# Two residual graph-attention layers with layer normalization over a shared adjacency matrix

A Trainium2 kernel in Tile, and a series of changes to it. Each change is traced through the code, then its result is given.

For each of 8 batches the kernel loads `x1`, transposes it on TensorE, projects it to `v` and to the source and destination scores, and runs two head groups of four heads over 16 row tiles. Each row tile builds masked scores on VectorE, exponentiates them on ScalarE with a row sum in `den`, transposes the probabilities through `mm` PSUM tiles and accumulates in an `acc` bank. The log-mask is built once, in batch 0 and head group 0, stored in `lmask_d`, and reloaded afterwards. The second layer forms `h1t`, `h2t` and `h3`, then runs `scores` one row ahead of `values`, which stores each normalized row tile to `out`. Tile derives every semaphore from the tile accesses, and each tag shares a fixed number of slots.

## The reference

~~~python
import numpy as np
import jax
import jax.numpy as jnp
def _softmax(x, axis=-1):
    return jax.nn.softmax(x, axis=axis)
def _gelu(x):
    return jax.nn.gelu(x, approximate=True)
def _silu(x):
    return jax.nn.silu(x)
def _sigmoid(x):
    return jax.nn.sigmoid(x)
def _layernorm(x, axis=-1, eps=1e-5):
    m = jnp.mean(x, axis=axis, keepdims=True)
    v = jnp.var(x, axis=axis, keepdims=True)
    return (x - m) / jnp.sqrt(v + eps)
def _scatter_add(tgt, idx, src, axis=0):
    return tgt.at[idx].add(src)
def _segment_sum(src, seg, n):
    return jax.ops.segment_sum(src, seg, n)
kernel_name = 'mk_adj_resnorm_d2_adj_256_488ef4'
def setup_inputs(seed: int = 0):
    np.random.seed(seed)
    _w = jnp.asarray
    def _rec_inputs():
        import jax
        import jax.numpy as jnp
        _gk = jax.random.key(seed)
        x = -0.000929 + 1 * jax.random.normal(jax.random.fold_in(_gk, 1), (8, 2048, 256), jnp.float32)
        _w = (1.0 + jnp.arange(2048, dtype=jnp.float32)) ** -0.5
        _w = _w / _w.mean()
        _pij = jnp.clip(0.015625 * _w[:, None] * _w[None, :], 0.0, 1.0)
        _a = jax.random.uniform(jax.random.fold_in(_gk, 2), (2048, 2048)) < _pij
        _a = jnp.logical_or(_a, jnp.eye(2048, dtype=bool))
        adj = _a.astype(jnp.int32)
        return x, adj
    x, adj = _rec_inputs()
    def _L0_gnn_setup():
        import jax, jax.numpy as jnp
        import numpy as np
        ALPHA = 0.2
        EPS = 1e-06
        key = jax.random.key(seed)
        ks = jax.random.split(key, 8)
        B, N, D, H = (2, 2048, 256, 8)
        dh = D // H
        x = jax.random.normal(ks[0], (B, N, D), dtype=jnp.float32)
        adj = jax.random.randint(ks[1], (N, N), 0, 2, dtype=jnp.int32)
        adj = jnp.maximum(adj, jnp.eye(N, dtype=jnp.int32))
        p = jax.random.uniform(ks[2], (B, N, N), dtype=jnp.float32)
        prior = p / jnp.sum(p, axis=-1, keepdims=True)
        W = jax.random.normal(ks[3], (H, D, dh), dtype=jnp.float32) * (1.0 / np.sqrt(D))
        a_src = jax.random.normal(ks[4], (H, dh), dtype=jnp.float32) * (1.0 / np.sqrt(dh))
        a_dst = jax.random.normal(ks[5], (H, dh), dtype=jnp.float32) * (1.0 / np.sqrt(dh))
        beta_tilde = jnp.ones((), dtype=jnp.float32)
        W_out = jax.random.normal(ks[6], (D, D), dtype=jnp.float32) * (1.0 / np.sqrt(D))
        return {'x': x, 'adj': adj, 'prior': prior, 'W': W, 'a_src': a_src, 'a_dst': a_dst, 'beta_tilde': beta_tilde, 'W_out': W_out}
    _L0_gnn_all = _L0_gnn_setup()
    _L0_gnn_in = {k: v for k, v in _L0_gnn_all.items() if k in ('W', 'a_src', 'a_dst', 'beta_tilde', 'W_out', )}
    del _L0_gnn_all
    def _L1_gnn_setup():
        import jax, jax.numpy as jnp
        import numpy as np
        ALPHA = 0.2
        NEG_INF = -1000000000000.0
        key = jax.random.key(seed)
        k1, k2, k3, k4, k5 = jax.random.split(key, 5)
        B, N, C_in, C_out = (8, 2048, 256, 256)
        inp = jax.random.normal(k1, (B, N, C_in), dtype=jnp.float32)
        adj = jax.random.randint(k2, (N, N), 0, 2, dtype=jnp.int32)
        limit = 1.414 * np.sqrt(6.0 / (C_in + C_out))
        W1 = jax.random.uniform(k3, (C_in, C_out), jnp.float32, -limit, limit)
        W2 = jax.random.uniform(k4, (C_in, C_out), jnp.float32, -limit, limit)
        W3 = jax.random.uniform(k5, (C_in, C_out), jnp.float32, -limit, limit)
        return {'inp': inp, 'adj': adj, 'W1': W1, 'W2': W2, 'W3': W3}
    _L1_gnn_all = _L1_gnn_setup()
    _L1_gnn_in = {k: v for k, v in _L1_gnn_all.items() if k in ('W1', 'W2', 'W3', )}
    del _L1_gnn_all
    return {
        "x": x,
        "adj": adj,
        "L0_gnn_W": _L0_gnn_in["W"],
        "L0_gnn_a_src": _L0_gnn_in["a_src"],
        "L0_gnn_a_dst": _L0_gnn_in["a_dst"],
        "L0_gnn_beta_tilde": _L0_gnn_in["beta_tilde"],
        "L0_gnn_W_out": _L0_gnn_in["W_out"],
        "L1_gnn_W1": _L1_gnn_in["W1"],
        "L1_gnn_W2": _L1_gnn_in["W2"],
        "L1_gnn_W3": _L1_gnn_in["W3"],
    }
def reference(x, adj, L0_gnn_W, L0_gnn_a_src, L0_gnn_a_dst, L0_gnn_beta_tilde, L0_gnn_W_out, L1_gnn_W1, L1_gnn_W2, L1_gnn_W3):
    import jax
    import jax.numpy as jnp
    def _L0_gnn_ref(x, adj, prior, W, a_src, a_dst, beta_tilde, W_out):
        import jax, jax.numpy as jnp
        import numpy as np
        ALPHA = 0.2
        EPS = 1e-06
        B, N, D = x.shape
        x_proj = jnp.einsum('bnd,hdf->bhnf', x, W)
        e_src = jnp.einsum('bhnf,hf->bhn', x_proj, a_src)
        e_dst = jnp.einsum('bhnf,hf->bhn', x_proj, a_dst)
        e = jax.nn.leaky_relu(e_src[..., :, None] + e_dst[..., None, :], ALPHA)
        beta = jax.nn.softplus(beta_tilde)
        e = e + (beta * jnp.log(prior + EPS))[:, None, :, :]
        neg_inf = jnp.finfo(e.dtype).min
        e = jnp.where(adj[None, None, :, :] > 0, e, neg_inf)
        attn = jax.nn.softmax(e, axis=-1)
        h = jnp.einsum('bhij,bhjf->bhif', attn, x_proj)
        h = h.transpose(0, 2, 1, 3).reshape(B, N, D)
        return h @ W_out.T
    def _L1_gnn_ref(inp, adj, W1, W2, W3):
        import jax, jax.numpy as jnp
        import numpy as np
        ALPHA = 0.2
        NEG_INF = -1000000000000.0
        h1 = jnp.einsum('bnc,cd->bnd', inp, W1)
        h2 = jnp.einsum('bnc,cd->bnd', inp, W2)
        h3 = jnp.einsum('bnc,cd->bnd', inp, W3)
        e = jnp.einsum('bnd,bmd->bnm', h1, h2)
        e = jax.nn.leaky_relu(e, ALPHA)
        e = jnp.where(adj[None, :, :] > 0, e, NEG_INF)
        attention = jax.nn.softmax(e, axis=-1)
        h_prime = jnp.einsum('bnm,bmd->bnd', attention, h3)
        return jax.nn.relu(h_prime)
    x = _layernorm(x + _L0_gnn_ref(x, adj, adj[None], L0_gnn_W, L0_gnn_a_src, L0_gnn_a_dst, L0_gnn_beta_tilde, L0_gnn_W_out), axis=-1)
    x = _layernorm(x + _L1_gnn_ref(x, adj, L1_gnn_W1, L1_gnn_W2, L1_gnn_W3), axis=-1)
    return x
~~~

## The kernel

This version passes the check below.

~~~python
from contextlib import ExitStack
import concourse.bass as bass
import concourse.tile as tile
from concourse import mybir
from concourse.bass import ds, ts
from concourse.masks import make_identity
from concourse._compat import with_exitstack
F32 = mybir.dt.float32
I32 = mybir.dt.int32
AF = mybir.ActivationFunctionType
ALU = mybir.AluOpType
AX = mybir.AxisListType
PSUM = bass.MemoryType.PSUM
DRAM = bass.MemoryType.DRAM
P = 128
ALPHA = 0.2
PRIOR_EPS = 1e-6
LN_EPS = 1e-5
FMAX = 3.4028234663852886e38
@with_exitstack
def kernel_body(
    ctx: ExitStack,
    tc: tile.TileContext,
    x: bass.AP,
    adj: bass.AP,
    w_proj: bass.AP,
    a_src: bass.AP,
    a_dst: bass.AP,
    beta_tilde: bass.AP,
    w_out: bass.AP,
    w1: bass.AP,
    w2: bass.AP,
    w3: bass.AP,
    out: bass.AP,
):
    nc = tc.nc
    B, N, D = x.shape
    H, _, DH = w_proj.shape
    NT = N // P
    KC = D // P
    HG = P // DH
    NG = H // HG
    HALF = 1024
    NH = N // HALF
    BK = 512
    JP = HALF // (HG * P)
    JT = HALF // P
    const = ctx.enter_context(tc.tile_pool(name="const", bufs=1))
    dram = ctx.enter_context(tc.tile_pool(name="dram", bufs=1, space=DRAM))
    big = ctx.enter_context(tc.tile_pool(name="big", bufs=6))
    rows = ctx.enter_context(tc.tile_pool(name="rows", bufs=1))
    lpool = ctx.enter_context(tc.tile_pool(name="lpool", bufs=2))
    probs = ctx.enter_context(tc.tile_pool(name="probs", bufs=8))
    ptp = ctx.enter_context(tc.tile_pool(name="ptp", bufs=2))
    small = ctx.enter_context(tc.tile_pool(name="small", bufs=3))
    ps = ctx.enter_context(tc.tile_pool(name="ps", bufs=3, space=PSUM))
    pacc = ctx.enter_context(tc.tile_pool(name="pacc", bufs=2, space=PSUM))
    def mm_tile(name):
        return ps.tile([P, HALF], F32, tag="mm", name=name)
    def acc_tile(name):
        return pacc.tile([P, BK], F32, tag="acc", name=name)
    def big_tile(name):
        return big.tile([P, 2 * N], F32, tag="big", name=name)
    ident = const.tile([P, P], F32)
    make_identity(nc, ident)
    eps_prior = const.tile([P, 1], F32)
    nc.vector.memset(eps_prior, PRIOR_EPS)
    minus_half = const.tile([P, 1], F32)
    nc.vector.memset(minus_half, -0.5)
    beta = const.tile([P, 4], F32)
    nc.sync.dma_start(beta[:, 0:1], bass.AP(tensor=beta_tilde.tensor, offset=beta_tilde.offset, ap=[[0, P], [1, 1]]))
    nc.vector.scalar_tensor_tensor(beta[:, 1:2], beta[:, 0:1], -1.0, beta[:, 0:1], ALU.mult, ALU.min)
    nc.scalar.activation(beta[:, 1:2], beta[:, 1:2], AF.Exp)
    nc.scalar.activation(beta[:, 2:3], beta[:, 1:2], AF.Ln, bias=1.0)
    nc.vector.scalar_tensor_tensor(beta[:, 3:4], beta[:, 0:1], 0.0, beta[:, 2:3], ALU.max, ALU.add)
    beta_c = beta[:, 3:4]
    wp = const.tile([P, KC, D + H], F32)
    wd = const.tile([P, KC, H], F32)
    for kc in range(KC):
        nc.sync.dma_start(
            wp[:, kc, 0:D].rearrange("p (h f) -> p h f", h=H),
            w_proj[:, kc * P:(kc + 1) * P, :].rearrange("h p f -> p h f"),
        )
    for a, dst in ((a_src, wp[:, :, D:D + H]), (a_dst, wd)):
        a_bc = probs.tile([P, D], F32, tag="probs", name="a_bc")
        nc.sync.dma_start(a_bc, bass.AP(tensor=a.tensor, offset=a.offset, ap=[[0, P], [1, D]]))
        for kc in range(KC):
            wa = probs.tile([P, D], F32, tag="probs", name="wa")
            nc.vector.tensor_mul(wa, wp[:, kc, 0:D], a_bc)
            nc.vector.tensor_reduce(dst[:, kc, :], wa.rearrange("p (h f) -> p h f", h=H), AX.X, ALU.add)
    wot = const.tile([P, KC, D], F32)
    wo = probs.tile([P, KC, D], F32, tag="probs", name="wo")
    nc.sync.dma_start(wo, w_out.rearrange("(k p) c -> p k c", p=P))
    for kc in range(KC):
        t = mm_tile("wo_t")
        for o in range(KC):
            nc.tensor.transpose(t[:, ts(o, P)], wo[:, o, ts(kc, P)], ident)
        nc.vector.tensor_copy(wot[:, kc, :], t[:, 0:D])
    w123 = []
    for i, w in enumerate((w1, w2, w3)):
        t = const.tile([P, KC, D], F32, name=f"w{i + 1}s")
        nc.sync.dma_start(t, w.rearrange("(k p) d -> p k d", p=P))
        w123.append(t)
    lmask_d = dram.tile([N, N], F32, name="lmask_d")
    def make_lmask(it):
        a = probs.tile([P, N], I32, tag="probs", name="adj_t")
        nc.sync.dma_start(a, adj[ts(it, P), :])
        l = lpool.tile([P, N], F32, tag="l", name="l")
        pen = probs.tile([P, N], F32, tag="probs", name="pen")
        nc.vector.tensor_scalar(l, a, 0.0, None, ALU.max)
        nc.vector.tensor_scalar(pen, a, 0.0, -FMAX, ALU.is_le, ALU.mult)
        nc.scalar.activation(l, l, AF.Ln, bias=eps_prior)
        nc.vector.scalar_tensor_tensor(l, l, beta_c, pen, ALU.mult, ALU.add)
        nc.gpsimd.dma_start(lmask_d[ts(it, P), :], l)
        return l
    def load_lmask(it):
        l = lpool.tile([P, N], F32, tag="l", name="l")
        nc.sync.dma_start(l, lmask_d[ts(it, P), :])
        return l
    def transpose_rows(src, name):
        flat = big_tile(name)
        dst = flat.rearrange("p (k n) -> p k n", k=KC)
        for kc in range(KC):
            for g in range(NH):
                t = mm_tile("tr")
                for j in range(JT):
                    nc.tensor.transpose(t[:, ts(j, P)], src[:, g * JT + j, ts(kc, P)], ident)
                nc.scalar.copy(dst[:, kc, ts(g, HALF)], t)
        return dst
    def layer_norm(dst, z):
        st = small.tile([P, nc.vector.BN_STATS_DIM], F32, name="st", bufs=2)
        nc.vector.bn_stats(st, z)
        mv = small.tile([P, nc.vector.BN_AGGR_DIM], F32, name="mv", bufs=2)
        nc.vector.bn_aggr(mv, st)
        rstd = small.tile([P, 2], F32, name="rstd", bufs=2)
        nc.gpsimd.tensor_scalar_add(rstd[:, 0:1], mv[:, 1:2], LN_EPS)
        nc.gpsimd.tensor_tensor(rstd[:, 1:2], rstd[:, 0:1], minus_half, ALU.pow)
        nc.vector.tensor_scalar(dst, z, mv[:, 0:1], rstd[:, 1:2], ALU.subtract, ALU.mult)
    for b in range(B):
        x1 = big_tile("x1").rearrange("p (t d) -> p t d", d=D)
        xb = x[b].rearrange("(t p) d -> p t d", p=P)
        for g in range(4):
            nc.sync.dma_start(x1[:, ts(g, NT // 4), :], xb[:, ts(g, NT // 4), :])
        xt = transpose_rows(x1, "xt")
        v = big_tile("v").rearrange("p (t d) -> p t d", d=D)
        es = small.tile([P, NT, H], F32, name="es", bufs=2)
        for g in range(NT // 2):
            t = mm_tile("proj").rearrange("p (k c) -> p k c", k=2)
            for k in range(2):
                for kc in range(KC):
                    nc.tensor.matmul(t[:, k, 0:D + H], xt[:, kc, ts(2 * g + k, P)], wp[:, kc, :],
                                     start=(kc == 0), stop=(kc == KC - 1))
            nc.scalar.copy(v[:, ts(g, 2), :], t[:, :, 0:D])
            nc.vector.tensor_scalar(es[:, ts(g, 2), :], t[:, :, D:D + H], 1.0 - ALPHA, None, ALU.mult)
        ed_t = rows.tile([H, N], F32, name="ed_t")
        for g in range(NH):
            t = mm_tile("edt")
            for c in range(HALF // BK):
                for kc in range(KC):
                    nc.tensor.matmul(t[0:H, ts(c, BK)], wd[:, kc, :], xt[:, kc, ds(g * HALF + c * BK, BK)],
                                     start=(kc == 0), stop=(kc == KC - 1))
            nc.vector.tensor_copy(ed_t[:, ts(g, HALF)], t[0:H, :])
        for hg in range(NG):
            eds = []
            for h in range(HG):
                ed = big_tile("ed").rearrange("p (s n) -> p s n", s=2)
                for g in range(NH):
                    t = mm_tile("edb")
                    for c in range(HALF // BK):
                        nc.tensor.matmul(
                            t[:, ts(c, BK)],
                            ident[0:H, hg * HG + h:hg * HG + h + 1].to_broadcast([H, P]),
                            ed_t[:, ds(g * HALF + c * BK, BK)],
                            start=True, stop=True,
                        )
                    nc.scalar.copy(ed[:, 0, ts(g, HALF)], t)
                    nc.vector.tensor_scalar(ed[:, 1, ts(g, HALF)], t, ALPHA, None, ALU.mult)
                eds.append(ed)
            for it in range(NT):
                l = make_lmask(it) if b == 0 and hg == 0 else load_lmask(it)
                neg = small.tile([P, HG], F32, tag="neg", name="neg")
                den = small.tile([P, HG], F32, tag="den", name="den")
                pr = []
                for h in range(HG):
                    p = probs.tile([P, N], F32, tag="probs", name="p")
                    hh = hg * HG + h
                    nc.vector.scalar_tensor_tensor(p, eds[h][:, 0, :], es[:, it, hh:hh + 1], eds[h][:, 1, :],
                                                   ALU.add, ALU.max)
                    nc.vector.tensor_tensor_reduce(p, p, l, -1.0, FMAX, ALU.add, ALU.min, neg[:, h:h + 1])
                    nc.scalar.activation(p, p, AF.Exp, bias=neg[:, h:h + 1], scale=-1.0,
                                         accum_out=den[:, h:h + 1])
                    pr.append(p)
                acc = acc_tile("acc0")
                for jp in range(NT // JP):
                    t = mm_tile("pt").rearrange("p (j h i) -> p j h i", j=JP, h=HG)
                    for k in range(JP):
                        for h in range(HG):
                            nc.tensor.transpose(t[:, k, h, :], pr[h][:, ts(jp * JP + k, P)], ident)
                    pt = ptp.tile([P, JP, HG, P], F32, tag="pt", name="pt_s")
                    nc.scalar.copy(pt, t)
                    for k in range(JP):
                        j = jp * JP + k
                        for h in range(HG):
                            hh = hg * HG + h
                            nc.tensor.matmul(acc[h * DH:(h + 1) * DH, 0:P], v[:, j, ts(hh, DH)], pt[:, k, h, :],
                                             start=(j == 0), stop=(j == NT - 1))
                rec = small.tile([P, HG, DH], F32, name="rec", bufs=1)
                nc.vector.reciprocal(rec, den.unsqueeze(2).to_broadcast([P, HG, DH]))
                rt = mm_tile("rt")
                nc.tensor.transpose(rt[:, 0:P], rec.rearrange("p h f -> p (h f)"), ident)
                rts = small.tile([P, P], F32, name="rts", bufs=1)
                nc.scalar.copy(rts, rt[:, 0:P])
                ht = small.tile([P, P], F32, name="ht", bufs=1)
                nc.vector.tensor_mul(ht, acc[:, 0:P], rts)
                y = mm_tile("y")
                nc.tensor.matmul(y[:, 0:D], ht, wot[:, hg, :], start=True, stop=True)
                nc.vector.tensor_add(x1[:, it, :], y[:, 0:D], x1[:, it, :])
                if hg == NG - 1:
                    layer_norm(x1[:, it, :], x1[:, it, :])
        x1t = transpose_rows(x1, "x1t")
        hts = []
        for i in range(2):
            ht = big_tile(f"h{i + 1}t").rearrange("p (k n) -> p k n", k=KC)
            for dc in range(KC):
                for g in range(NH):
                    t = mm_tile("h12")
                    for c in range(HALF // BK):
                        for kc in range(KC):
                            nc.tensor.matmul(t[:, ts(c, BK)], w123[i][:, kc, ts(dc, P)],
                                             x1t[:, kc, ds(g * HALF + c * BK, BK)],
                                             start=(kc == 0), stop=(kc == KC - 1))
                    (nc.scalar.copy if g % 2 else nc.vector.tensor_copy)(ht[:, dc, ts(g, HALF)], t)
            hts.append(ht)
        h1t, h2t = hts
        h3 = big_tile("h3").rearrange("p (t d) -> p t d", d=D)
        TB = HALF // D
        for g in range(NT // TB):
            t = mm_tile("h3p").rearrange("p (k d) -> p k d", d=D)
            for k in range(TB):
                for kc in range(KC):
                    nc.tensor.matmul(t[:, k, :], x1t[:, kc, ts(g * TB + k, P)], w123[2][:, kc, :],
                                     start=(kc == 0), stop=(kc == KC - 1))
            nc.scalar.copy(h3[:, ts(g, TB), :], t)
        def scores(it):
            l = load_lmask(it)
            nc.gpsimd.tensor_scalar(l, l, 0.0, -FMAX, ALU.min, ALU.max)
            p = probs.tile([P, N], F32, tag="probs", name="p1")
            for g in range(NH):
                t = mm_tile("e")
                for c in range(HALF // BK):
                    for kc in range(KC):
                        nc.tensor.matmul(t[:, ts(c, BK)], h1t[:, kc, ts(it, P)],
                                         h2t[:, kc, ds(g * HALF + c * BK, BK)],
                                         start=(kc == 0), stop=(kc == KC - 1))
                nc.scalar.mul(p[:, ts(g, HALF)], t, ALPHA)
                nc.vector.tensor_tensor(p[:, ts(g, HALF)], t, p[:, ts(g, HALF)], ALU.max)
            neg = small.tile([P, 1], F32, tag="neg", name="neg1")
            den = small.tile([P, 1], F32, tag="den", name="den1")
            nc.vector.tensor_tensor_reduce(p, p, l, -1.0, FMAX, ALU.add, ALU.min, neg)
            nc.scalar.activation(p, p, AF.Exp, bias=neg, scale=-1.0, accum_out=den)
            return p, den
        def values(it, p, den):
            acc = acc_tile("acc1")
            for g in range(NH):
                t = mm_tile("pt1")
                for k in range(JT):
                    nc.tensor.transpose(t[:, ts(k, P)], p[:, ts(g * JT + k, P)], ident)
                pt = ptp.tile([P, HALF], F32, tag="pt", name="pt1_s")
                (nc.scalar.copy if g % 2 else nc.vector.tensor_copy)(pt, t)
                for k in range(JT):
                    j = g * JT + k
                    nc.tensor.matmul(acc[:, 0:D], pt[:, ts(k, P)], h3[:, j, :], start=(j == 0), stop=(j == NT - 1))
            rec = small.tile([P, 1], F32, name="rec1", bufs=2)
            nc.vector.reciprocal(rec, den)
            z = small.tile([P, D], F32, name="z", bufs=2)
            nc.vector.tensor_scalar(z, acc[:, 0:D], rec, 0.0, ALU.mult, ALU.max)
            nc.vector.tensor_add(z, z, x1[:, it, :])
            layer_norm(z, z)
            nc.gpsimd.dma_start(out[b, ts(it, P), :], z)
        ahead = scores(0)
        for it in range(NT):
            now, ahead = ahead, scores(it + 1) if it + 1 < NT else None
            values(it, *now)
_INS = ['x', 'adj', 'L0_gnn_W', 'L0_gnn_a_src', 'L0_gnn_a_dst', 'L0_gnn_beta_tilde', 'L0_gnn_W_out',
        'L1_gnn_W1', 'L1_gnn_W2', 'L1_gnn_W3']
_OUTS = [((8, 2048, 256), 'float32')]
def kernel(**inputs):
    import numpy as _np
    import concourse.bacc as _bacc
    import concourse.tile as _tile
    from concourse import mybir as _mybir
    from concourse.bass_utils import run_bass_kernel_spmd as _run
    nc = _bacc.Bacc("TRN2", target_bir_lowering=False, num_devices=1)
    arrays, args = {}, []
    for name in _INS:
        a = _np.ascontiguousarray(inputs[name])
        if a.ndim == 0:
            a = a.reshape(1)
        arrays[f"in_{name}_dram"] = a
        args.append(nc.dram_tensor(f"in_{name}_dram", a.shape, _mybir.dt.from_np(a.dtype), kind="ExternalInput").ap())
    for i, (shape, dtype) in enumerate(_OUTS):
        dt = _mybir.dt.from_np(_np.dtype(dtype))
        args.append(nc.dram_tensor(f"out_{i}_dram", shape, dt, kind="ExternalOutput").ap())
    with _tile.TileContext(nc) as tc:
        kernel_body(tc, *args)
    r = _run(nc, [arrays], core_ids=[0])
    got = tuple(r.results[0][f"out_{i}_dram"] for i in range(len(_OUTS)))
    return got[0]
~~~

## The check

Each version is built for the chip and then run in the instruction-level simulator with its race detector on. The run must end, and the outputs must be finite and agree with the reference within bounds. A version can fail by a data race (a PSUM bank conflict among them), a semaphore race, a deadlock, NaN or inf, wrong values, a read of memory that it has not written, or a refusal by the build. The simulator fills memory that was never written with NaN and refuses most reads of bytes that still belong to an earlier tile. Tile gives a tile its slot at its first write; tiles of one tag take their slots in the order in which the code first writes them, while other ready work may be reordered; a deadlock over slots is found when the kernel is built.

## Change 1, to the kernel above

~~~diff
--- before.py
+++ after.py
@@ -204,7 +204,7 @@
                             hh = hg * HG + h
                             nc.tensor.matmul(acc[h * DH:(h + 1) * DH, 0:P], v[:, j, ts(hh, DH)], pt[:, k, h, :],
                                              start=(j == 0), stop=(j == NT - 1))
-                rec = small.tile([P, HG, DH], F32, name="rec", bufs=1)
+                rec = small.tile([P, HG, DH], F32, name="rec", bufs=2)
                 nc.vector.reciprocal(rec, den.unsqueeze(2).to_broadcast([P, HG, DH]))
                 rt = mm_tile("rt")
                 nc.tensor.transpose(rt[:, 0:P], rec.rearrange("p h f -> p (h f)"), ident)
~~~

The change gives the tile `rec` of the first layer two slots in the pool `small` in place of one. Two things are to be checked: whether all SBUF pools together still fit in a partition with the second `rec` slot, and whether each `rec` slot is rewritten by `nc.vector.reciprocal` only after the transpose into `rt` has read its earlier contents.

`rec` is `[P, HG, DH]`, 4 × 32 fp32 values or 512 bytes, so two slots take 1024. The rest of `small` is `es` 2 × 512, `neg` and `den` 3 × 32 each, `rts` and `ht` 512 each, `rec1` 2 × 32, `z` 2 × 1024, and two slots of at least 32 bytes for each of `st`, `mv` and `rstd`: 4544 bytes. With `rec` the pool needs 5568.

The pools opened before it take 10976 for `const`, 98304 for `big`, 8192 for `rows`, 16384 for `lpool`, 65536 for `probs` and 8192 for `ptp`, together 207584. The Trainium skill, page "SBUF — State Buffer", leaves 224 − 16 = 208 KiB, which is 212992 bytes. No more than 5408 remain for `small`, at least 160 fewer than it needs.

The rewriting of `rec` is in order: the reciprocal of row `it` would take the slot of row `it` − 2, whose only reader is the transpose into `rt`, and Tile makes the new write wait for that reader. The pool itself does not fit.

Verdict: the build refuses it.

Result: the version was refused by the build.

~~~text
ValueError: Not enough space for pool "small" with 5.4375 kb per partition, max_allocated=0 in MemoryType.SB. There was 5.125 kb per partition left
  Pool allocated at kernel.py:55
  line 305, in kernel: kernel_body(tc, *args)
~~~

## Change 2, to the kernel above

~~~diff
--- before.py
+++ after.py
@@ -208,9 +208,9 @@
                 nc.vector.reciprocal(rec, den.unsqueeze(2).to_broadcast([P, HG, DH]))
                 rt = mm_tile("rt")
                 nc.tensor.transpose(rt[:, 0:P], rec.rearrange("p h f -> p (h f)"), ident)
-                rts = small.tile([P, P], F32, name="rts", bufs=1)
+                rts = small.tile([P, P], F32, name="rts", bufs=2)
                 nc.scalar.copy(rts, rt[:, 0:P])
-                ht = small.tile([P, P], F32, name="ht", bufs=1)
+                ht = small.tile([P, P], F32, name="ht", bufs=2)
                 nc.vector.tensor_mul(ht, acc[:, 0:P], rts)
                 y = mm_tile("y")
                 nc.tensor.matmul(y[:, 0:D], ht, wot[:, hg, :], start=True, stop=True)
~~~

The change gives the tiles `rts` and `ht` of the first layer two slots each in the pool `small` in place of one. Two things are to be checked: whether each slot of `rts` and `ht` is rewritten only after the multiply or matmul that reads its earlier contents, and whether all SBUF pools together still fit in a partition with the two added slots.

`rts` is written by `nc.scalar.copy(rts, rt[:, 0:P])` and read by the multiply into `ht`; `ht` is read by the matmul into `y`. With two slots, row `it` takes the slot of row `it` − 2 in each tag, and Tile holds the new first write until that tile's reader has finished. Both readers are traced before the rewrite and need nothing later, so this place holds.

Each of the two tiles is `[P, P]` in fp32, 512 bytes, so four slots take 2048. `small` also holds `es` 1024, `neg` and `den` 192 together, `rec` 512, `rec1` 64, `z` 2048 and at least 192 for `st`, `mv` and `rstd` at 32 bytes a slot. The pool needs 6080 bytes.

Before it come `const` 10976, `big` 98304, `rows` 8192, `lpool` 16384, `probs` 65536 and `ptp` 8192, a sum of 207584. The Trainium skill, page "SBUF — State Buffer", leaves 208 KiB after the descriptor scratch, 212992 bytes. At most 5408 are free, so `small` exceeds the partition by at least 672 bytes.

Verdict: the build refuses it.

Result: the version was refused by the build.

~~~text
ValueError: Not enough space for pool "small" with 5.9375 kb per partition, max_allocated=0 in MemoryType.SB. There was 5.125 kb per partition left
  Pool allocated at kernel.py:55
  line 305, in kernel: kernel_body(tc, *args)
~~~

## Change 3, to the kernel above

~~~diff
--- before.py
+++ after.py
@@ -241,7 +241,7 @@
                     nc.tensor.matmul(t[:, k, :], x1t[:, kc, ts(g * TB + k, P)], w123[2][:, kc, :],
                                      start=(kc == 0), stop=(kc == KC - 1))
             nc.scalar.copy(h3[:, ts(g, TB), :], t)
-        def scores(it):
+        for it in range(NT):
             l = load_lmask(it)
             nc.gpsimd.tensor_scalar(l, l, 0.0, -FMAX, ALU.min, ALU.max)
             p = probs.tile([P, N], F32, tag="probs", name="p1")
@@ -258,8 +258,6 @@
             den = small.tile([P, 1], F32, tag="den", name="den1")
             nc.vector.tensor_tensor_reduce(p, p, l, -1.0, FMAX, ALU.add, ALU.min, neg)
             nc.scalar.activation(p, p, AF.Exp, bias=neg, scale=-1.0, accum_out=den)
-            return p, den
-        def values(it, p, den):
             acc = acc_tile("acc1")
             for g in range(NH):
                 t = mm_tile("pt1")
@@ -277,10 +275,6 @@
             nc.vector.tensor_add(z, z, x1[:, it, :])
             layer_norm(z, z)
             nc.gpsimd.dma_start(out[b, ts(it, P), :], z)
-        ahead = scores(0)
-        for it in range(NT):
-            now, ahead = ahead, scores(it + 1) if it + 1 < NT else None
-            values(it, *now)
 _INS = ['x', 'adj', 'L0_gnn_W', 'L0_gnn_a_src', 'L0_gnn_a_dst', 'L0_gnn_beta_tilde', 'L0_gnn_W_out',
         'L1_gnn_W1', 'L1_gnn_W2', 'L1_gnn_W3']
 _OUTS = [((8, 2048, 256), 'float32')]
~~~

The change replaces `scores`, `values` and their one-row-ahead loop with a single loop that does both parts for each `it` in turn. Two things are to be checked: whether the second half of the body uses the `p` and `den` of the same `it`, and whether first writes in the new order let every `mm`, `acc` and `probs` slot come free.

Inside the single loop `p` and `den` are bound once per `it`: the Exp activation writes `p` and its row sum `accum_out=den`. The transposes `p[:, ts(g * JT + k, P)]` and `nc.vector.reciprocal(rec, den)` follow in the same iteration, before either name is bound again. The residual and the store use `x1[:, it, :]` and `out[b, ts(it, P), :]` with the same `it`, so score row and value row agree.

`mm` has three slots, and a row first writes two `e` tiles and then two `pt1` tiles. An `e` tile ends with `nc.scalar.mul` and the maximum, a `pt1` tile with its copy into `pt`. Each of those readers is printed before the next `mm` first write. `acc` has two slots and one tile per row, read by the scaling into `z`. `probs` has eight slots and one `p` per row, last read by the transposes with `g` = 1. `neg` and `den` have three slots each, and both are read within their row, as are the tiles `l`, `pt`, `rec1`, `z` and those of `layer_norm`.

Every wait for a slot thus points to readers earlier in the code, whose inputs are earlier still, so no circle can close.

Verdict: it passes the check.

Result: the version passed the check.

## Change 4, to the kernel above

~~~diff
--- before.py
+++ after.py
@@ -50,9 +50,9 @@
     big = ctx.enter_context(tc.tile_pool(name="big", bufs=6))
     rows = ctx.enter_context(tc.tile_pool(name="rows", bufs=1))
     lpool = ctx.enter_context(tc.tile_pool(name="lpool", bufs=2))
-    probs = ctx.enter_context(tc.tile_pool(name="probs", bufs=8))
-    ptp = ctx.enter_context(tc.tile_pool(name="ptp", bufs=2))
-    small = ctx.enter_context(tc.tile_pool(name="small", bufs=3))
+    probs = ctx.enter_context(tc.tile_pool(name="probs", bufs=6))
+    ptp = ctx.enter_context(tc.tile_pool(name="ptp", bufs=3))
+    small = ctx.enter_context(tc.tile_pool(name="small", bufs=4))
     ps = ctx.enter_context(tc.tile_pool(name="ps", bufs=3, space=PSUM))
     pacc = ctx.enter_context(tc.tile_pool(name="pacc", bufs=2, space=PSUM))
     def mm_tile(name):
@@ -128,11 +128,11 @@
                 nc.scalar.copy(dst[:, kc, ts(g, HALF)], t)
         return dst
     def layer_norm(dst, z):
-        st = small.tile([P, nc.vector.BN_STATS_DIM], F32, name="st", bufs=2)
+        st = small.tile([P, nc.vector.BN_STATS_DIM], F32, name="st")
         nc.vector.bn_stats(st, z)
-        mv = small.tile([P, nc.vector.BN_AGGR_DIM], F32, name="mv", bufs=2)
+        mv = small.tile([P, nc.vector.BN_AGGR_DIM], F32, name="mv")
         nc.vector.bn_aggr(mv, st)
-        rstd = small.tile([P, 2], F32, name="rstd", bufs=2)
+        rstd = small.tile([P, 2], F32, name="rstd")
         nc.gpsimd.tensor_scalar_add(rstd[:, 0:1], mv[:, 1:2], LN_EPS)
         nc.gpsimd.tensor_tensor(rstd[:, 1:2], rstd[:, 0:1], minus_half, ALU.pow)
         nc.vector.tensor_scalar(dst, z, mv[:, 0:1], rstd[:, 1:2], ALU.subtract, ALU.mult)
@@ -160,6 +160,7 @@
                     nc.tensor.matmul(t[0:H, ts(c, BK)], wd[:, kc, :], xt[:, kc, ds(g * HALF + c * BK, BK)],
                                      start=(kc == 0), stop=(kc == KC - 1))
             nc.vector.tensor_copy(ed_t[:, ts(g, HALF)], t[0:H, :])
+        h_first = rows.tile([P, NG - 1, N], F32, name="h_first")
         for hg in range(NG):
             eds = []
             for h in range(HG):
@@ -204,19 +205,24 @@
                             hh = hg * HG + h
                             nc.tensor.matmul(acc[h * DH:(h + 1) * DH, 0:P], v[:, j, ts(hh, DH)], pt[:, k, h, :],
                                              start=(j == 0), stop=(j == NT - 1))
-                rec = small.tile([P, HG, DH], F32, name="rec", bufs=1)
+                rec = small.tile([P, HG, DH], F32, name="rec", bufs=2)
                 nc.vector.reciprocal(rec, den.unsqueeze(2).to_broadcast([P, HG, DH]))
                 rt = mm_tile("rt")
                 nc.tensor.transpose(rt[:, 0:P], rec.rearrange("p h f -> p (h f)"), ident)
-                rts = small.tile([P, P], F32, name="rts", bufs=1)
+                rts = small.tile([P, P], F32, name="rts", bufs=2)
                 nc.scalar.copy(rts, rt[:, 0:P])
-                ht = small.tile([P, P], F32, name="ht", bufs=1)
-                nc.vector.tensor_mul(ht, acc[:, 0:P], rts)
+                if hg < NG - 1:
+                    nc.vector.tensor_mul(h_first[:, hg, ts(it, P)], acc[:, 0:P], rts)
+                    continue
+                h_last = small.tile([P, P], F32, name="h_last", bufs=2)
+                nc.vector.tensor_mul(h_last, acc[:, 0:P], rts)
                 y = mm_tile("y")
-                nc.tensor.matmul(y[:, 0:D], ht, wot[:, hg, :], start=True, stop=True)
-                nc.vector.tensor_add(x1[:, it, :], y[:, 0:D], x1[:, it, :])
-                if hg == NG - 1:
-                    layer_norm(x1[:, it, :], x1[:, it, :])
+                for g in range(NG):
+                    lhs = h_first[:, g, ts(it, P)] if g < NG - 1 else h_last
+                    nc.tensor.matmul(y[:, 0:D], lhs, wot[:, g, :], start=(g == 0), stop=(g == NG - 1))
+                z = small.tile([P, D], F32, tag="z", name="z", bufs=3)
+                nc.vector.tensor_add(z, y[:, 0:D], x1[:, it, :])
+                layer_norm(x1[:, it, :], z)
         x1t = transpose_rows(x1, "x1t")
         hts = []
         for i in range(2):
~~~

The change resizes `probs`, `ptp` and `small`, keeps the first head group's result in `h_first`, and accumulates both groups' output projection in `y` before one residual addition. Two things are to be checked: whether the `z` tiles in `small`, requested with `bufs=3` and `bufs=2`, can be allocated together, and whether all SBUF pools fit in a partition with `h_first` and the new slot counts.

The first layer now asks for `small.tile([P, D], F32, tag="z", name="z", bufs=3)`. The second layer, inside `values`, still asks for `small.tile([P, D], F32, name="z", bufs=2)` with no explicit tag, and the default tag is `z`. Both requests go to the pool `small`. Tiles of one tag share one set of `bufs` slots, so the tag `z` is given two different sizes, three and two.

In batch 0 the first request is traced at `hg` = 1 and fixes three slots. `scores(0)` and `scores(1)` follow, and then `values(0)` reaches its own `z` request with two. The two requests contradict each other, and tracing cannot go past that `tile` call.

The bytes are not what decides. `const` 10976, `big` 98304, `rows` 16384, `lpool` 16384, `probs` 6 × 8192 = 49152 and `ptp` 3 × 4096 = 12288 make 203488. `small`, with three `z` slots and 32 bytes per slot for the statistics tiles, adds 7872, for 211360 against about 208 KiB. The conflicting slot counts of `z` alone refuse the kernel.

Verdict: the build refuses it.

Result: the version was refused by the build.

~~~text
AssertionError: In a pool, same tags must have the same bufs, align_bytes and offset, but bufs 2 != 3 or align_bytes 32 != 32 or offset None != None for z
  line 311, in kernel: kernel_body(tc, *args)
  line 289, in kernel_body: values(it, *now)
  line 281, in values: z = small.tile([P, D], F32, name="z", bufs=2)
~~~
